# A change to a kernel

A Trainium2 kernel in Tile. Each change is traced through the code before it is run; then its result is given, and at the end why.

## The reference

~~~python
import numpy as np
import jax
import jax.numpy as jnp
def _softmax(x, axis=-1):
    return jax.nn.softmax(x, axis=axis)
def _gelu(x):
    return jax.nn.gelu(x, approximate=True)
def _silu(x):
    return jax.nn.silu(x)
def _sigmoid(x):
    return jax.nn.sigmoid(x)
def _layernorm(x, axis=-1, eps=1e-05):
    m = jnp.mean(x, axis=axis, keepdims=True)
    v = jnp.var(x, axis=axis, keepdims=True)
    return (x - m) / jnp.sqrt(v + eps)
def _scatter_add(tgt, idx, src, axis=0):
    return tgt.at[idx].add(src)
def _segment_sum(src, seg, n):
    return jax.ops.segment_sum(src, seg, n)
kernel_name = 'mk_macaron_d1_jaxref_r8_b32a26'
def setup_inputs(seed: int=0):
    np.random.seed(seed)
    _w = jnp.asarray
    def _L0_attn_setup():
        import jax, jax.numpy as jnp
        import numpy as np
        D_MODEL = 256
        N_HEADS = 16
        HEAD_DIM = D_MODEL // N_HEADS
        ROPE_THETA = 10000.0
        BATCH = 2
        SEQ_LEN = 256
        def _apply_rope(x):
            S = x.shape[2]
            inv_freq = 1.0 / ROPE_THETA ** (jnp.arange(0, HEAD_DIM, 2, dtype=jnp.float32) / HEAD_DIM)
            t = jnp.arange(S, dtype=jnp.float32)
            freqs = jnp.outer(t, inv_freq)
            cos = jnp.cos(freqs)
            sin = jnp.sin(freqs)
            x1 = x[..., 0::2]
            x2 = x[..., 1::2]
            rot = jnp.stack([x1 * cos - x2 * sin, x1 * sin + x2 * cos], axis=-1)
            return rot.reshape(x.shape)
        key = jax.random.key(seed)
        ks = jax.random.split(key, 5)
        scale = 1.0 / np.sqrt(D_MODEL)
        x = jax.random.normal(ks[0], (BATCH, SEQ_LEN, D_MODEL), dtype=jnp.float32)
        Wq = jax.random.normal(ks[1], (D_MODEL, D_MODEL), dtype=jnp.float32) * scale
        Wk = jax.random.normal(ks[2], (D_MODEL, D_MODEL), dtype=jnp.float32) * scale
        Wv = jax.random.normal(ks[3], (D_MODEL, D_MODEL), dtype=jnp.float32) * scale
        Wo = jax.random.normal(ks[4], (D_MODEL, D_MODEL), dtype=jnp.float32) * scale
        return {'x': x, 'Wq': Wq, 'Wk': Wk, 'Wv': Wv, 'Wo': Wo}
    _L0_attn_in = _L0_attn_setup()
    def _L0_ffn_setup():
        import jax, jax.numpy as jnp
        import numpy as np
        EPS = 1e-08
        def _bit_quant(w):
            scale = jnp.maximum(jnp.mean(jnp.abs(w)), EPS)
            w_ternary = jnp.clip(jnp.round(w / scale), -1.0, 1.0)
            return w + jax.lax.stop_gradient(w_ternary - w)
        key = jax.random.key(seed)
        k = jax.random.split(key, 5)
        emb, dff = (256, 1024)
        B, S = (4, 256)
        x = jax.random.normal(k[0], (B, S, emb), dtype=jnp.float32)
        w1 = jax.random.normal(k[1], (dff, emb), dtype=jnp.float32) * 0.02
        b1 = jax.random.normal(k[2], (dff,), dtype=jnp.float32) * 0.02
        w2 = jax.random.normal(k[3], (emb, dff), dtype=jnp.float32) * 0.02
        b2 = jax.random.normal(k[4], (emb,), dtype=jnp.float32) * 0.02
        return {'x': x, 'w1': w1, 'b1': b1, 'w2': w2, 'b2': b2}
    _L0_ffn_in = _L0_ffn_setup()
    _d = {'L0_attn_x': _L0_attn_in['x'], 'L0_attn_Wq': _L0_attn_in['Wq'], 'L0_attn_Wk': _L0_attn_in['Wk'], 'L0_attn_Wv': _L0_attn_in['Wv'], 'L0_attn_Wo': _L0_attn_in['Wo'], 'L0_ffn_w1': _L0_ffn_in['w1'], 'L0_ffn_b1': _L0_ffn_in['b1'], 'L0_ffn_w2': _L0_ffn_in['w2'], 'L0_ffn_b2': _L0_ffn_in['b2']}
    _x0 = _d['L0_attn_x']
    _d['L0_attn_x'] = jax.random.normal(jax.random.fold_in(jax.random.key(seed), 1), (16, 256, 256), dtype=_x0.dtype)
    del _x0
    return _d
def reference(L0_attn_x, L0_attn_Wq, L0_attn_Wk, L0_attn_Wv, L0_attn_Wo, L0_ffn_w1, L0_ffn_b1, L0_ffn_w2, L0_ffn_b2):
    def _L0_attn_ref(x, Wq, Wk, Wv, Wo):
        import jax, jax.numpy as jnp
        import numpy as np
        D_MODEL = 256
        N_HEADS = 16
        HEAD_DIM = D_MODEL // N_HEADS
        ROPE_THETA = 10000.0
        BATCH = 2
        SEQ_LEN = 256
        def _apply_rope(x):
            S = x.shape[2]
            inv_freq = 1.0 / ROPE_THETA ** (jnp.arange(0, HEAD_DIM, 2, dtype=jnp.float32) / HEAD_DIM)
            t = jnp.arange(S, dtype=jnp.float32)
            freqs = jnp.outer(t, inv_freq)
            cos = jnp.cos(freqs)
            sin = jnp.sin(freqs)
            x1 = x[..., 0::2]
            x2 = x[..., 1::2]
            rot = jnp.stack([x1 * cos - x2 * sin, x1 * sin + x2 * cos], axis=-1)
            return rot.reshape(x.shape)
        B, S, _ = x.shape
        q = (x @ Wq.T).reshape(B, S, N_HEADS, HEAD_DIM).transpose(0, 2, 1, 3)
        k = (x @ Wk.T).reshape(B, S, N_HEADS, HEAD_DIM).transpose(0, 2, 1, 3)
        v = (x @ Wv.T).reshape(B, S, N_HEADS, HEAD_DIM).transpose(0, 2, 1, 3)
        q = _apply_rope(q)
        k = _apply_rope(k)
        scores = jnp.einsum('bhqd,bhkd->bhqk', q, k) / np.sqrt(HEAD_DIM).astype(np.float32)
        causal = jnp.tril(jnp.ones((S, S), dtype=bool))
        scores = jnp.where(causal, scores, -jnp.inf)
        attn = jax.nn.softmax(scores, axis=-1)
        out = jnp.einsum('bhqk,bhkd->bhqd', attn, v)
        out = out.transpose(0, 2, 1, 3).reshape(B, S, N_HEADS * HEAD_DIM)
        return out @ Wo.T
    def _L0_ffn_ref(x, w1, b1, w2, b2):
        import jax, jax.numpy as jnp
        import numpy as np
        EPS = 1e-08
        def _bit_quant(w):
            scale = jnp.maximum(jnp.mean(jnp.abs(w)), EPS)
            w_ternary = jnp.clip(jnp.round(w / scale), -1.0, 1.0)
            return w + jax.lax.stop_gradient(w_ternary - w)
        w1q = _bit_quant(w1)
        w2q = _bit_quant(w2)
        h = jnp.einsum('bsd,fd->bsf', x, w1q) + b1
        h = jax.nn.gelu(h, approximate=False)
        return jnp.einsum('bsf,df->bsd', h, w2q) + b2
    x = L0_attn_x
    x = x + 0.5 * _L0_ffn_ref(_layernorm(x, axis=-1), L0_ffn_w1, L0_ffn_b1, L0_ffn_w2, L0_ffn_b2)
    x = x + _L0_attn_ref(_layernorm(x, axis=-1), L0_attn_Wq, L0_attn_Wk, L0_attn_Wv, L0_attn_Wo)
    x = x + 0.5 * _L0_ffn_ref(_layernorm(x, axis=-1), L0_ffn_w1, L0_ffn_b1, L0_ffn_w2, L0_ffn_b2)
    return x
_drawn_inputs = setup_inputs
def setup_inputs(seed=0):
    import zlib
    import numpy as np
    out = dict(_drawn_inputs(seed))
    spreads = {}
    factors = {'L0_attn_Wq': 8.0,
     'L0_attn_Wk': 8.0,
     'L0_attn_Wv': 8.0,
     'L0_attn_Wo': 8.0,
     'L0_ffn_b1': 8.0,
     'L0_ffn_b2': 200.0}
    for name, (base, spread) in spreads.items():
        noise = np.random.default_rng([zlib.crc32(name.encode()), seed]).standard_normal(out[name].shape)
        drawn = base * np.exp(spread * noise) if base else spread * noise
        out[name] = jnp.asarray(drawn.astype(out[name].dtype))
    for name, factor in factors.items():
        out[name] = (out[name] * factor).astype(out[name].dtype)
    return out
~~~

## The kernel

This version passes the check below.

~~~python
from contextlib import ExitStack
import concourse.bass as bass
import concourse.tile as tile
from concourse import mybir
from concourse.masks import make_causal_mask, make_identity
from concourse._compat import with_exitstack
FP = mybir.dt.float32
AF = mybir.ActivationFunctionType
ALU = mybir.AluOpType
AX = mybir.AxisListType
PSUM = bass.MemoryType.PSUM
P = 128
D = 256
KC = D // P
FF = 1024
NFC = FF // P
H = 16
HD = D // H
S = 256
LN_EPS = 1e-5
QUANT_EPS = 1e-8
MASKED = -1e30
@with_exitstack
def kernel_body(
    ctx: ExitStack,
    tc: tile.TileContext,
    x: bass.AP,
    wqkvT: bass.AP,
    woT: bass.AP,
    w1T: bass.AP,
    b1T: bass.AP,
    w2T: bass.AP,
    b2: bass.AP,
    rope_c: bass.AP,
    rope_s: bass.AP,
    out: bass.AP,
):
    nc = tc.nc
    NT = x.shape[0]
    NB = NT // S
    NTILE = NT // P
    BT = 4
    TB = BT * P
    NBLK = NT // TB
    const = ctx.enter_context(tc.tile_pool(name="const", bufs=1))
    state = ctx.enter_context(tc.tile_pool(name="state", bufs=1))
    w1q = const.tile([P, KC, FF], FP, name="w1q")
    w2q = const.tile([P, NFC, D], FP, name="w2q")
    wqkv = const.tile([P, KC, 3 * D], FP, name="wqkv")
    wo = const.tile([P, KC, D], FP, name="wo")
    b1_sb = const.tile([P, NFC], FP, name="b1_sb")
    b2_sb = const.tile([P, D], FP, name="b2_sb")
    cos_sb = const.tile([P, 2, HD], FP, name="cos_sb")
    sin_sb = const.tile([P, 2, HD], FP, name="sin_sb")
    xs = [state.tile([P, BT, D], FP, name=f"x_{i}") for i in range(NBLK)]
    nc.sync.dma_start(out=w1q, in_=w1T.rearrange("(k p) f -> p k f", p=P))
    nc.scalar.dma_start(out=w2q, in_=w2T.rearrange("(k p) d -> p k d", p=P))
    for i in range(NBLK):
        nc.sync.dma_start(
            out=xs[i],
            in_=x[i * TB : (i + 1) * TB, :].rearrange("(n p) d -> p n d", p=P),
        )
    nc.scalar.dma_start(out=b1_sb, in_=b1T)
    nc.scalar.dma_start(out=b2_sb, in_=b2.to_broadcast([P, D]))
    nc.scalar.dma_start(out=wqkv, in_=wqkvT.rearrange("(k p) f -> p k f", p=P))
    nc.scalar.dma_start(out=wo, in_=woT.rearrange("(k p) f -> p k f", p=P))
    nc.scalar.dma_start(out=cos_sb, in_=rope_c.rearrange("(c p) d -> p c d", p=P))
    nc.scalar.dma_start(out=sin_sb, in_=rope_s.rearrange("(c p) d -> p c d", p=P))
    ident = const.tile([P, P], FP, name="ident")
    make_identity(nc, ident)
    averaging = const.tile([P, P], FP, name="averaging")
    nc.gpsimd.memset(averaging, 1.0 / (D * FF))
    eps_sb = const.tile([P, 1], FP, name="eps_sb")
    nc.gpsimd.memset(eps_sb, LN_EPS)
    mask_q = const.tile([P, P], FP, name="mask_q")
    make_causal_mask(nc, mask_q, mask_val=MASKED)
    mask_k = const.tile([P, P], FP, name="mask_k")
    nc.gpsimd.memset(mask_k, 0.0)
    nc.gpsimd.affine_select(
        out=mask_k,
        in_=mask_k,
        compare_op=ALU.is_ge,
        fill=MASKED,
        base=0,
        pattern=[[1, P]],
        channel_multiplier=-1,
    )
    strips = [state.tile([P, 2, 2 * H, 32], FP, name=f"strips_{i}") for i in range(2)]
    vals = [state.tile([P, 2, H, P], FP, name=f"vals_{i}") for i in range(3)]
    def head_columns(t, c, base, n):
        at = t[:, c, :, :]
        return bass.AP(
            tensor=at.tensor, offset=at.offset + base, ap=[at.ap[0], [1024, 2], [144, n], [1, HD]]
        )
    for i in range(2):
        nc.gpsimd.memset(strips[i], 0.0)
        nc.gpsimd.memset(strips[i][:, :, H:, HD : HD + 1], 1.0)
    for v in vals:
        nc.gpsimd.memset(v, 0.0)
        for c in range(2):
            nc.gpsimd.memset(head_columns(v, c, 64, 4), 1.0)
            nc.gpsimd.memset(head_columns(v, c, 512, 4), 1.0)
    mv = [state.tile([P, NTILE, 2], FP, name=f"mv_{i}") for i in range(3)]
    rstd = [state.tile([P, NTILE], FP, name=f"rstd_{i}") for i in range(3)]
    small = ctx.enter_context(tc.tile_pool(name="small", bufs=4))
    def tokens(n):
        return xs[n // BT][:, n % BT, :]
    def stats(ln, n):
        st = small.tile([P, 6], FP, name="st")
        nc.vector.bn_stats(st, tokens(n))
        nc.vector.bn_aggr(mv[ln][:, n, :], st)
    def finish_stats(ln):
        sd = small.tile([P, NTILE], FP, name="sd")
        nc.scalar.activation(sd, mv[ln][:, :, 1], AF.Sqrt, bias=eps_sb)
        nc.vector.reciprocal(rstd[ln], sd)
    def normalize(ln, n, to):
        nc.vector.tensor_scalar(
            to,
            tokens(n),
            mv[ln][:, n, 0:1],
            rstd[ln][:, n : n + 1],
            ALU.subtract,
            ALU.mult,
        )
    with tc.tile_pool(name="quant", bufs=2) as qp, tc.tile_pool(
        name="quant_ps", bufs=2, space=PSUM
    ) as qps:
        for w in (w1q, w2q):
            flat = w.rearrange("p a b -> p (a b)")
            total = small.tile([P, 1], FP, name="total")
            nc.vector.tensor_reduce(total, flat, AX.X, ALU.add, apply_absolute_value=True)
            mean = qps.tile([P, 1], FP, name="mean")
            nc.tensor.matmul(mean, averaging, total, start=True, stop=True)
            half = small.tile([P, 2], FP, name="half")
            nc.vector.tensor_scalar(half[:, 0:1], mean, QUANT_EPS, 0.5, ALU.max, ALU.mult)
            nc.vector.tensor_scalar(half[:, 1:2], mean, QUANT_EPS, -0.5, ALU.max, ALU.mult)
            above = qp.tile([P, KC * FF], FP, name="above")
            nc.vector.tensor_scalar(above, flat, half[:, 0:1], None, ALU.is_gt)
            minus = qp.tile([P, KC * FF], FP, name="minus")
            nc.vector.scalar_tensor_tensor(
                minus, flat, half[:, 1:2], above, ALU.is_lt, ALU.subtract
            )
            nc.vector.tensor_add(minus, minus, flat)
            nc.vector.tensor_sub(flat, flat, minus)
        for n in range(NTILE):
            stats(0, n)
        finish_stats(0)
    def ffn(ln, after):
        with tc.tile_pool(name=f"ffn{ln}", bufs=2) as pool, tc.tile_pool(
            name=f"ffn{ln}_tp", bufs=2, space=PSUM
        ) as ps_t, tc.tile_pool(name=f"ffn{ln}_h", bufs=4, space=PSUM) as ps_h, tc.tile_pool(
            name=f"ffn{ln}_y", bufs=2, space=PSUM
        ) as ps_y:
            def prepare(i):
                xn = pool.tile([P, BT, D], FP, name="xn")
                for t in range(BT):
                    normalize(ln, i * BT + t, xn[:, t, :])
                xnT = pool.tile([P, KC, TB], FP, name="xnT")
                for k in range(KC):
                    tp = ps_t.tile([P, TB], FP, name="tp")
                    for t in range(BT):
                        nc.tensor.transpose(
                            tp[:, t * P : (t + 1) * P], xn[:, t, k * P : (k + 1) * P], ident
                        )
                    nc.vector.tensor_copy(xnT[:, k, :], tp)
                return xnT
            def up(i, xnT):
                hT = pool.tile([P, NFC, TB], FP, name="hT")
                for f in range(NFC):
                    h = ps_h.tile([P, TB], FP, name="h")
                    for k in range(KC):
                        nc.tensor.matmul(
                            h,
                            w1q[:, k, f * P : (f + 1) * P],
                            xnT[:, k, :],
                            start=(k == 0),
                            stop=(k == KC - 1),
                        )
                    nc.scalar.activation(hT[:, f, :], h, AF.Gelu, bias=b1_sb[:, f : f + 1])
                return hT
            def down(i, hT):
                for t in range(BT):
                    y = ps_y.tile([P, D], FP, name="y")
                    for f in range(NFC):
                        nc.tensor.matmul(
                            y,
                            hT[:, f, t * P : (t + 1) * P],
                            w2q[:, f, :],
                            start=(f == 0),
                            stop=(f == NFC - 1),
                        )
                    yb = pool.tile([P, D], FP, name="yb")
                    nc.vector.tensor_add(yb, y, b2_sb)
                    xt = xs[i][:, t, :]
                    nc.vector.scalar_tensor_tensor(xt, yb, 0.5, xt, ALU.mult, ALU.add)
                    after(i, t)
            xnT = prepare(0)
            waiting = None
            for i in range(NBLK):
                hT = up(i, xnT)
                if i + 1 < NBLK:
                    xnT = prepare(i + 1)
                if waiting is not None:
                    down(*waiting)
                waiting = (i, hT)
            down(*waiting)
    ffn(0, lambda i, t: stats(1, i * BT + t))
    finish_stats(1)
    with tc.tile_pool(name="proj", bufs=2) as pp, tc.tile_pool(
        name="heads", bufs=2
    ) as hp, tc.tile_pool(name="probs", bufs=3) as prp, tc.tile_pool(
        name="ps_sc", bufs=2, space=PSUM
    ) as ps_sc, tc.tile_pool(name="ps_av", bufs=2, space=PSUM) as ps_av, tc.tile_pool(
        name="ps_mm", bufs=2, space=PSUM
    ) as ps_mm:
        qT, kT, mT, oT, av = {}, {}, {}, {}, {}
        def project(b):
            xn = pp.tile([P, 2, D], FP, name="xn_a")
            for c in range(2):
                normalize(1, 2 * b + c, xn[:, c, :])
            tp = ps_mm.tile([P, KC, S], FP, name="mm")
            for k in range(KC):
                for c in range(2):
                    nc.tensor.transpose(
                        tp[:, k, c * P : (c + 1) * P], xn[:, c, k * P : (k + 1) * P], ident
                    )
            xnT = pp.tile([P, KC, S], FP, name="xnT_a")
            nc.scalar.copy(xnT, tp)
            for c in range(2):
                qk = ps_mm.tile([P, 2 * H, HD], FP, name="mm")
                v = ps_mm.tile([P, 2, 8, HD], FP, name="mm")
                for to, cols in ((qk, slice(0, 2 * D)), (v, slice(2 * D, 3 * D))):
                    for k in range(KC):
                        nc.tensor.matmul(
                            to,
                            xnT[:, k, c * P : (c + 1) * P],
                            wqkv[:, k, cols],
                            start=(k == 0),
                            stop=(k == KC - 1),
                        )
                t1 = pp.tile([P, 2 * H, HD], FP, name="t1")
                t2 = pp.tile([P, 2 * H, HD], FP, name="t2")
                cos = cos_sb[:, c, :].unsqueeze(1)
                sin = sin_sb[:, c, :].unsqueeze(1)
                nc.vector.tensor_mul(t1, qk, cos.to_broadcast([P, 2 * H, HD]))
                for o in range(2):
                    nc.vector.tensor_mul(
                        t2[:, :, o::2],
                        qk[:, :, 1 - o :: 2],
                        sin[:, :, o::2].to_broadcast([P, 2 * H, HD // 2]),
                    )
                nc.gpsimd.tensor_add(strips[b % 2][:, c, :, 0:HD], t1, t2)
                nc.scalar.copy(head_columns(vals[b % 3], c, 0, 8), v)
        def turn(b, to, first, groups):
            tp = ps_mm.tile([P, 2, S], FP, name="mm")
            for n, g in enumerate(groups):
                for c in range(2):
                    h = first + 4 * g
                    nc.tensor.transpose(
                        tp[:, n, c * P : (c + 1) * P],
                        strips[b % 2][:, c, h : h + 4, :].rearrange("p h d -> p (h d)"),
                        ident,
                    )
            nc.scalar.copy(to[:, groups[0] : groups[-1] + 1, :], tp)
        def turn_all(b):
            qT[b] = hp.tile([P, 4, S], FP, name="qT")
            kT[b] = hp.tile([P, 4, S], FP, name="kT", bufs=3)
            for groups in ((0, 1), (2, 3)):
                turn(b, qT[b], 0, groups)
                turn(b, kT[b], H, groups)
        def turn_max(b, half):
            if half == 0:
                mT[b] = hp.tile([P, 4, S], FP, name="mT")
            turn(b, mT[b], 0, (2 * half, 2 * half + 1))
        def diagonals(sc):
            return sc.rearrange("p h (d w) -> p h d w", w=2 * P)[:, :, :, 0:P]
        def mask_diagonals(sc, mask):
            nc.vector.tensor_add(
                diagonals(sc),
                diagonals(sc),
                mask.unsqueeze(1).unsqueeze(1).to_broadcast([P, 2, 2, P]),
            )
        def maxima(b, p):
            sc = ps_sc.tile([P, 2, 512], FP, name="sc")
            for j in range(2):
                h = 2 * p + j
                rows, g = slice(32 * (h % 4), 32 * (h % 4) + HD), h // 4
                for c in range(2):
                    nc.tensor.matmul(
                        sc[:, j, c * P : c * P + (c + 1) * P],
                        qT[b][rows, g, c * P : (c + 1) * P],
                        kT[b][rows, g, 0 : (c + 1) * P],
                        start=True,
                        stop=True,
                    )
            mask_diagonals(sc, mask_q)
            for c in range(2):
                nc.vector.tensor_reduce(
                    strips[b % 2][:, c, 2 * p : 2 * p + 2, HD],
                    sc[:, :, c * P : c * P + (c + 1) * P],
                    AX.X,
                    ALU.max,
                    negate=True,
                )
        def weights(b, p):
            sc = ps_sc.tile([P, 2, 512], FP, name="sc")
            for j in range(2):
                h = 2 * p + j
                rows, g = slice(32 * (h % 4), 32 * (h % 4) + HD + 1), h // 4
                for c in range(2):
                    nc.tensor.matmul(
                        sc[:, j, c * S : S + c * P],
                        kT[b][rows, g, c * P : (c + 1) * P],
                        mT[b][rows, g, c * P : S],
                        start=True,
                        stop=True,
                    )
            mask_diagonals(sc, mask_k)
            pT = prp.tile([P, 2, S + P], FP, name="pT")
            nc.scalar.activation(pT, sc[:, :, 0 : S + P], AF.Exp, scale=HD**-0.5)
            return pT
        def attend(b, p, pT):
            if p % 2 == 0:
                av[b] = ps_av.tile([P, S], FP, name="av")
            for j in range(2):
                for c in range(2):
                    nc.tensor.matmul(
                        av[b][:, c * P : S],
                        vals[b % 3][:, c, 2 * p + j, :],
                        pT[:, j, c * S : S + c * P],
                        start=(p % 2 == 0 and j == 0 and c == 0),
                        stop=(p % 2 == 1 and j == 1 and c == 1),
                    )
            if p % 2 == 1:
                g = p // 2
                if g == 0:
                    oT[b] = pp.tile([P, KC, S], FP, name="oT")
                own = slice(64 * (g % 2), 64 * (g % 2) + 64)
                other = slice(64 - 64 * (g % 2), 128 - 64 * (g % 2))
                inv = pp.tile([P, S], FP, name="inv")
                nc.vector.reciprocal(inv[own, :], av[b][other, :])
                nc.vector.tensor_mul(oT[b][own, g // 2, :], av[b][own, :], inv[own, :])
        def project_out(b):
            y = ps_mm.tile([P, 2, D], FP, name="mm")
            for c in range(2):
                for k in range(KC):
                    nc.tensor.matmul(
                        y[:, c, :],
                        oT[b][:, k, c * P : (c + 1) * P],
                        wo[:, k, :],
                        start=(k == 0),
                        stop=(k == KC - 1),
                    )
            at = 2 * b % BT
            xt = xs[2 * b // BT][:, at : at + 2, :]
            nc.vector.tensor_add(xt, y, xt)
            for c in range(2):
                stats(2, 2 * b + c)
        NP = H // 2
        project(0)
        turn_all(0)
        waiting = None
        for b in range(NB + 1):
            for p in range(NP):
                pT = weights(b - 1, p) if b > 0 else None
                if b < NB:
                    maxima(b, p)
                if waiting is not None:
                    attend(*waiting)
                waiting = (b - 1, p, pT) if b > 0 else None
                if p == 1 and b > 0:
                    turn_max(b - 1, 1)
                if p == 2:
                    if b > 1:
                        project_out(b - 2)
                    if b + 1 < NB:
                        project(b + 1)
                if p == 5:
                    if b + 1 < NB:
                        turn_all(b + 1)
                    if b < NB:
                        turn_max(b, 0)
        attend(*waiting)
        project_out(NB - 1)
    finish_stats(2)
    def store(i, t):
        if t == BT - 1:
            nc.sync.dma_start(
                out=out[i * TB : (i + 1) * TB, :].rearrange("(n p) d -> p n d", p=P),
                in_=xs[i],
            )
    ffn(2, store)
def _rope_tables():
    import numpy as np
    inv_freq = (
        1.0 / np.float32(10000.0) ** (np.arange(0, HD, 2, dtype=np.float32) / np.float32(HD))
    ).astype(np.float32)
    freqs = np.outer(np.arange(S, dtype=np.float32), inv_freq).astype(np.float32)
    cos, sin = np.cos(freqs), np.sin(freqs)
    c = np.stack([cos, cos], axis=-1).reshape(S, HD)
    s = np.stack([-sin, sin], axis=-1).reshape(S, HD)
    return np.ascontiguousarray(c, np.float32), np.ascontiguousarray(s, np.float32)
def kernel(**inputs):
    import numpy as np
    import concourse.bacc as bacc
    from concourse.bass_utils import run_bass_kernel_spmd
    a = {name: np.asarray(v) for name, v in inputs.items()}
    x = a["L0_attn_x"]
    rope_c, rope_s = _rope_tables()
    arrays = {
        "x": x.reshape(-1, D),
        "wqkvT": np.concatenate(
            [a["L0_attn_Wq"].T, a["L0_attn_Wk"].T, a["L0_attn_Wv"].T], axis=1
        ),
        "woT": a["L0_attn_Wo"].T,
        "w1T": a["L0_ffn_w1"].T,
        "b1T": a["L0_ffn_b1"].reshape(NFC, P).T,
        "w2T": a["L0_ffn_w2"].T,
        "b2": a["L0_ffn_b2"].reshape(1, D),
        "rope_c": rope_c,
        "rope_s": rope_s,
    }
    arrays = {f"in_{name}_dram": np.ascontiguousarray(v) for name, v in arrays.items()}
    nc = bacc.Bacc("TRN2", target_bir_lowering=False, num_devices=1)
    args = [
        nc.dram_tensor(name, v.shape, mybir.dt.from_np(v.dtype), kind="ExternalInput").ap()
        for name, v in arrays.items()
    ]
    args.append(nc.dram_tensor("out_0_dram", (x.shape[0] * S, D), FP, kind="ExternalOutput").ap())
    with tile.TileContext(nc) as tc:
        kernel_body(tc, *args)
    r = run_bass_kernel_spmd(nc, [arrays], core_ids=[0])
    return r.results[0]["out_0_dram"].reshape(x.shape)
~~~

## The check

Each version is built for the chip and then run in the instruction-level simulator with its race detector on. The run must end, and the outputs must be finite and agree with the reference within bounds. A version can fail by a data race, a semaphore race, a deadlock, NaN or inf, wrong values, a read of memory that it has not written, or a refusal by the build. The simulator fills memory that was never written with NaN and refuses most reads of bytes that still belong to an earlier tile. Tile gives a tile its slot at its first write; tiles of one tag take their slots in the order in which the code first writes them, while other ready work may be reordered; a deadlock over slots is found when the kernel is built.

## Change 1, to the kernel above

~~~diff
--- before.py
+++ after.py
@@ -5,6 +5,7 @@
 from concourse.masks import make_causal_mask, make_identity
 from concourse._compat import with_exitstack
 FP = mybir.dt.float32
+FR = mybir.dt.float32r
 AF = mybir.ActivationFunctionType
 ALU = mybir.AluOpType
 AX = mybir.AxisListType
@@ -70,8 +71,6 @@
     make_identity(nc, ident)
     averaging = const.tile([P, P], FP, name="averaging")
     nc.gpsimd.memset(averaging, 1.0 / (D * FF))
-    eps_sb = const.tile([P, 1], FP, name="eps_sb")
-    nc.gpsimd.memset(eps_sb, LN_EPS)
     mask_q = const.tile([P, P], FP, name="mask_q")
     make_causal_mask(nc, mask_q, mask_val=MASKED)
     mask_k = const.tile([P, P], FP, name="mask_k")
@@ -85,21 +84,23 @@
         pattern=[[1, P]],
         channel_multiplier=-1,
     )
+    mask_qr = const.tile([P, 2, P], FR, name="mask_qr")
+    mask_kr = const.tile([P, 2, P], FR, name="mask_kr")
+    for i in range(2):
+        nc.vector.tensor_copy(mask_qr[:, i, :], mask_q)
+        nc.vector.tensor_copy(mask_kr[:, i, :], mask_k)
+    ident_r = const.tile([P, P], FR, name="ident_r")
+    nc.vector.tensor_copy(ident_r, ident)
+    power = const.tile([P, BT], FP, name="power")
+    nc.gpsimd.memset(power, -0.5)
     strips = [state.tile([P, 2, 2 * H, 32], FP, name=f"strips_{i}") for i in range(2)]
-    vals = [state.tile([P, 2, H, P], FP, name=f"vals_{i}") for i in range(3)]
-    def head_columns(t, c, base, n):
-        at = t[:, c, :, :]
-        return bass.AP(
-            tensor=at.tensor, offset=at.offset + base, ap=[at.ap[0], [1024, 2], [144, n], [1, HD]]
-        )
+    vals = [state.tile([P, 2, H, 32], FP, name=f"vals_{i}") for i in range(4)]
     for i in range(2):
         nc.gpsimd.memset(strips[i], 0.0)
         nc.gpsimd.memset(strips[i][:, :, H:, HD : HD + 1], 1.0)
     for v in vals:
         nc.gpsimd.memset(v, 0.0)
-        for c in range(2):
-            nc.gpsimd.memset(head_columns(v, c, 64, 4), 1.0)
-            nc.gpsimd.memset(head_columns(v, c, 512, 4), 1.0)
+        nc.gpsimd.memset(v[:, :, :, HD : HD + 1], 1.0)
     mv = [state.tile([P, NTILE, 2], FP, name=f"mv_{i}") for i in range(3)]
     rstd = [state.tile([P, NTILE], FP, name=f"rstd_{i}") for i in range(3)]
     small = ctx.enter_context(tc.tile_pool(name="small", bufs=4))
@@ -109,10 +110,14 @@
         st = small.tile([P, 6], FP, name="st")
         nc.vector.bn_stats(st, tokens(n))
         nc.vector.bn_aggr(mv[ln][:, n, :], st)
-    def finish_stats(ln):
-        sd = small.tile([P, NTILE], FP, name="sd")
-        nc.scalar.activation(sd, mv[ln][:, :, 1], AF.Sqrt, bias=eps_sb)
-        nc.vector.reciprocal(rstd[ln], sd)
+    def finish_stats(ln, first, n):
+        var = small.tile([P, BT], FP, name="var")
+        nc.gpsimd.tensor_scalar(
+            var[:, 0:n], mv[ln][:, first : first + n, 1], LN_EPS, 1.0, ALU.add, ALU.mult
+        )
+        nc.gpsimd.tensor_tensor(
+            rstd[ln][:, first : first + n], var[:, 0:n], power[:, 0:n], ALU.pow
+        )
     def normalize(ln, n, to):
         nc.vector.tensor_scalar(
             to,
@@ -142,9 +147,6 @@
             )
             nc.vector.tensor_add(minus, minus, flat)
             nc.vector.tensor_sub(flat, flat, minus)
-        for n in range(NTILE):
-            stats(0, n)
-        finish_stats(0)
     def ffn(ln, after):
         with tc.tile_pool(name=f"ffn{ln}", bufs=2) as pool, tc.tile_pool(
             name=f"ffn{ln}_tp", bufs=2, space=PSUM
@@ -152,6 +154,10 @@
             name=f"ffn{ln}_y", bufs=2, space=PSUM
         ) as ps_y:
             def prepare(i):
+                if ln == 0:
+                    for t in range(BT):
+                        stats(0, i * BT + t)
+                    finish_stats(0, i * BT, BT)
                 xn = pool.tile([P, BT, D], FP, name="xn")
                 for t in range(BT):
                     normalize(ln, i * BT + t, xn[:, t, :])
@@ -204,17 +210,21 @@
                     down(*waiting)
                 waiting = (i, hT)
             down(*waiting)
-    ffn(0, lambda i, t: stats(1, i * BT + t))
-    finish_stats(1)
+    def after_first(i, t):
+        stats(1, i * BT + t)
+        if t == BT - 1:
+            finish_stats(1, i * BT, BT)
+    ffn(0, after_first)
     with tc.tile_pool(name="proj", bufs=2) as pp, tc.tile_pool(
         name="heads", bufs=2
-    ) as hp, tc.tile_pool(name="probs", bufs=3) as prp, tc.tile_pool(
+    ) as hp, tc.tile_pool(name="probs", bufs=4) as prp, tc.tile_pool(
         name="ps_sc", bufs=2, space=PSUM
-    ) as ps_sc, tc.tile_pool(name="ps_av", bufs=2, space=PSUM) as ps_av, tc.tile_pool(
-        name="ps_mm", bufs=2, space=PSUM
+    ) as ps_sc, tc.tile_pool(name="ps_av", bufs=1, space=PSUM) as ps_av, tc.tile_pool(
+        name="ps_mm", bufs=3, space=PSUM
     ) as ps_mm:
-        qT, kT, mT, oT, av = {}, {}, {}, {}, {}
-        def project(b):
+        xnT, qT, kT, mT, av, o, oT = {}, {}, {}, {}, {}, {}, {}
+        pT = {}
+        def turn_x(b):
             xn = pp.tile([P, 2, D], FP, name="xn_a")
             for c in range(2):
                 normalize(1, 2 * b + c, xn[:, c, :])
@@ -224,33 +234,33 @@
                     nc.tensor.transpose(
                         tp[:, k, c * P : (c + 1) * P], xn[:, c, k * P : (k + 1) * P], ident
                     )
-            xnT = pp.tile([P, KC, S], FP, name="xnT_a")
-            nc.scalar.copy(xnT, tp)
-            for c in range(2):
-                qk = ps_mm.tile([P, 2 * H, HD], FP, name="mm")
-                v = ps_mm.tile([P, 2, 8, HD], FP, name="mm")
-                for to, cols in ((qk, slice(0, 2 * D)), (v, slice(2 * D, 3 * D))):
-                    for k in range(KC):
-                        nc.tensor.matmul(
-                            to,
-                            xnT[:, k, c * P : (c + 1) * P],
-                            wqkv[:, k, cols],
-                            start=(k == 0),
-                            stop=(k == KC - 1),
-                        )
-                t1 = pp.tile([P, 2 * H, HD], FP, name="t1")
-                t2 = pp.tile([P, 2 * H, HD], FP, name="t2")
-                cos = cos_sb[:, c, :].unsqueeze(1)
-                sin = sin_sb[:, c, :].unsqueeze(1)
-                nc.vector.tensor_mul(t1, qk, cos.to_broadcast([P, 2 * H, HD]))
-                for o in range(2):
-                    nc.vector.tensor_mul(
-                        t2[:, :, o::2],
-                        qk[:, :, 1 - o :: 2],
-                        sin[:, :, o::2].to_broadcast([P, 2 * H, HD // 2]),
-                    )
-                nc.gpsimd.tensor_add(strips[b % 2][:, c, :, 0:HD], t1, t2)
-                nc.scalar.copy(head_columns(vals[b % 3], c, 0, 8), v)
+            xnT[b] = pp.tile([P, KC, S], FP, name="xnT_a")
+            nc.scalar.copy(xnT[b], tp)
+        def project(b, c):
+            qk = ps_mm.tile([P, 2 * H, HD], FP, name="mm")
+            v = ps_mm.tile([P, H, HD], FP, name="mm")
+            for to, cols in ((qk, slice(0, 2 * D)), (v, slice(2 * D, 3 * D))):
+                for k in range(KC):
+                    nc.tensor.matmul(
+                        to,
+                        xnT[b][:, k, c * P : (c + 1) * P],
+                        wqkv[:, k, cols],
+                        start=(k == 0),
+                        stop=(k == KC - 1),
+                    )
+            t1 = pp.tile([P, 2 * H, HD], FP, name="t1")
+            t2 = pp.tile([P, 2 * H, HD], FP, name="t2")
+            cos = cos_sb[:, c, :].unsqueeze(1)
+            sin = sin_sb[:, c, :].unsqueeze(1)
+            nc.vector.tensor_mul(t1, qk, cos.to_broadcast([P, 2 * H, HD]))
+            for i in range(2):
+                nc.vector.tensor_mul(
+                    t2[:, :, i::2],
+                    qk[:, :, 1 - i :: 2],
+                    sin[:, :, i::2].to_broadcast([P, 2 * H, HD // 2]),
+                )
+            nc.gpsimd.tensor_add(strips[b % 2][:, c, :, 0:HD], t1, t2)
+            nc.scalar.copy(vals[b % 4][:, c, :, 0:HD], v)
         def turn(b, to, first, groups):
             tp = ps_mm.tile([P, 2, S], FP, name="mm")
             for n, g in enumerate(groups):
@@ -262,84 +272,107 @@
                         ident,
                     )
             nc.scalar.copy(to[:, groups[0] : groups[-1] + 1, :], tp)
-        def turn_all(b):
-            qT[b] = hp.tile([P, 4, S], FP, name="qT")
-            kT[b] = hp.tile([P, 4, S], FP, name="kT", bufs=3)
-            for groups in ((0, 1), (2, 3)):
-                turn(b, qT[b], 0, groups)
-                turn(b, kT[b], H, groups)
+        def turn_qk(b, half):
+            if half == 0:
+                qT[b] = hp.tile([P, 4, S], FP, name="qT")
+                kT[b] = hp.tile([P, 4, S], FP, name="kT", bufs=3)
+            groups = (2 * half, 2 * half + 1)
+            turn(b, qT[b], 0, groups)
+            turn(b, kT[b], H, groups)
         def turn_max(b, half):
             if half == 0:
                 mT[b] = hp.tile([P, 4, S], FP, name="mT")
             turn(b, mT[b], 0, (2 * half, 2 * half + 1))
-        def diagonals(sc):
-            return sc.rearrange("p h (d w) -> p h d w", w=2 * P)[:, :, :, 0:P]
-        def mask_diagonals(sc, mask):
-            nc.vector.tensor_add(
-                diagonals(sc),
-                diagonals(sc),
-                mask.unsqueeze(1).unsqueeze(1).to_broadcast([P, 2, 2, P]),
+        def diagonals(t):
+            return t.rearrange("p h (d w) -> p h d w", w=2 * P)[:, :, :, 0:P]
+        def scores(bw, pw, bm, pm):
+            w = ps_sc.tile([P, 2, 512], FP, name="sc_w", bufs=1) if bw is not None else None
+            m = ps_sc.tile([P, 2, 512], FP, name="sc_m", bufs=1) if bm is not None else None
+            for c in range(2):
+                for j in range(2):
+                    if w is not None:
+                        h = 2 * pw + j
+                        rows, g = slice(32 * (h % 4), 32 * (h % 4) + HD + 1), h // 4
+                        nc.tensor.matmul(
+                            w[:, j, c * S : S + c * P],
+                            kT[bw][rows, g, c * P : (c + 1) * P],
+                            mT[bw][rows, g, c * P : S],
+                            start=(c == 0),
+                            stop=False,
+                        )
+                    if m is not None:
+                        h = 2 * pm + j
+                        rows, g = slice(32 * (h % 4), 32 * (h % 4) + HD), h // 4
+                        nc.tensor.matmul(
+                            m[:, j, c * P : c * P + (c + 1) * P],
+                            qT[bm][rows, g, c * P : (c + 1) * P],
+                            kT[bm][rows, g, 0 : (c + 1) * P],
+                            start=(c == 0),
+                            stop=False,
+                        )
+            for t, mask in ((m, mask_qr), (w, mask_kr)):
+                for j in range(2 if t is not None else 0):
+                    nc.tensor.matmul(
+                        diagonals(t)[:, j, :, :], ident_r, mask, start=False, stop=True
+                    )
+            if m is not None:
+                for c in range(2):
+                    nc.vector.tensor_reduce(
+                        strips[bm % 2][:, c, 2 * pm : 2 * pm + 2, HD],
+                        m[:, :, c * P : c * P + (c + 1) * P],
+                        AX.X,
+                        ALU.max,
+                        negate=True,
+                    )
+            if w is not None:
+                t = prp.tile([P, 2, S + P], FP, name="pT")
+                nc.scalar.activation(t, w[:, :, 0 : S + P], AF.Exp, scale=HD**-0.5)
+                pT[bw, pw] = t
+        def attend(b, g):
+            if g % 2 == 0:
+                av[b] = ps_av.tile([P, 2, S], FP, name="av")
+            for c in range(2):
+                for r in range(4):
+                    nc.tensor.matmul(
+                        av[b][32 * r : 32 * r + 32, g % 2, c * P : S],
+                        vals[b % 4][:, c, 4 * g + r, :],
+                        pT[b, 2 * g + r // 2][:, r % 2, c * S : S + c * P],
+                        start=(c == 0),
+                        stop=(c == 1),
+                    )
+            if g % 2 == 1:
+                avs = pp.tile([P, 2, S], FP, name="avs")
+                nc.scalar.copy(avs, av[b])
+                av[b] = avs
+        def divide(b, half):
+            if half == 0:
+                o[b] = pp.tile([P, 2, H, HD], FP, name="o")
+            tp = ps_mm.tile([P, 2, 8, 32], FP, name="mm")
+            for c in range(2):
+                for n in range(2):
+                    nc.tensor.transpose(
+                        tp[:, c, 4 * n : 4 * n + 4, :].rearrange("p h d -> p (h d)"),
+                        av[b][:, n, c * P : (c + 1) * P],
+                        ident,
+                    )
+            inv = pp.tile([P, 2, 8, 1], FP, name="inv")
+            nc.vector.reciprocal(inv, tp[:, :, :, HD : HD + 1])
+            nc.vector.tensor_mul(
+                o[b][:, :, 8 * half : 8 * half + 8, :],
+                tp[:, :, :, 0:HD],
+                inv.to_broadcast([P, 2, 8, HD]),
             )
-        def maxima(b, p):
-            sc = ps_sc.tile([P, 2, 512], FP, name="sc")
-            for j in range(2):
-                h = 2 * p + j
-                rows, g = slice(32 * (h % 4), 32 * (h % 4) + HD), h // 4
+        def turn_out(b):
+            tp = ps_mm.tile([P, KC, S], FP, name="mm")
+            for k in range(KC):
                 for c in range(2):
-                    nc.tensor.matmul(
-                        sc[:, j, c * P : c * P + (c + 1) * P],
-                        qT[b][rows, g, c * P : (c + 1) * P],
-                        kT[b][rows, g, 0 : (c + 1) * P],
-                        start=True,
-                        stop=True,
-                    )
-            mask_diagonals(sc, mask_q)
-            for c in range(2):
-                nc.vector.tensor_reduce(
-                    strips[b % 2][:, c, 2 * p : 2 * p + 2, HD],
-                    sc[:, :, c * P : c * P + (c + 1) * P],
-                    AX.X,
-                    ALU.max,
-                    negate=True,
-                )
-        def weights(b, p):
-            sc = ps_sc.tile([P, 2, 512], FP, name="sc")
-            for j in range(2):
-                h = 2 * p + j
-                rows, g = slice(32 * (h % 4), 32 * (h % 4) + HD + 1), h // 4
-                for c in range(2):
-                    nc.tensor.matmul(
-                        sc[:, j, c * S : S + c * P],
-                        kT[b][rows, g, c * P : (c + 1) * P],
-                        mT[b][rows, g, c * P : S],
-                        start=True,
-                        stop=True,
-                    )
-            mask_diagonals(sc, mask_k)
-            pT = prp.tile([P, 2, S + P], FP, name="pT")
-            nc.scalar.activation(pT, sc[:, :, 0 : S + P], AF.Exp, scale=HD**-0.5)
-            return pT
-        def attend(b, p, pT):
-            if p % 2 == 0:
-                av[b] = ps_av.tile([P, S], FP, name="av")
-            for j in range(2):
-                for c in range(2):
-                    nc.tensor.matmul(
-                        av[b][:, c * P : S],
-                        vals[b % 3][:, c, 2 * p + j, :],
-                        pT[:, j, c * S : S + c * P],
-                        start=(p % 2 == 0 and j == 0 and c == 0),
-                        stop=(p % 2 == 1 and j == 1 and c == 1),
-                    )
-            if p % 2 == 1:
-                g = p // 2
-                if g == 0:
-                    oT[b] = pp.tile([P, KC, S], FP, name="oT")
-                own = slice(64 * (g % 2), 64 * (g % 2) + 64)
-                other = slice(64 - 64 * (g % 2), 128 - 64 * (g % 2))
-                inv = pp.tile([P, S], FP, name="inv")
-                nc.vector.reciprocal(inv[own, :], av[b][other, :])
-                nc.vector.tensor_mul(oT[b][own, g // 2, :], av[b][own, :], inv[own, :])
+                    nc.tensor.transpose(
+                        tp[:, k, c * P : (c + 1) * P],
+                        o[b][:, c, 8 * k : 8 * k + 8, :].rearrange("p h d -> p (h d)"),
+                        ident,
+                    )
+            oT[b] = pp.tile([P, KC, S], FP, name="oT")
+            nc.scalar.copy(oT[b], tp)
         def project_out(b):
             y = ps_mm.tile([P, 2, D], FP, name="mm")
             for c in range(2):
@@ -356,33 +389,56 @@
             nc.vector.tensor_add(xt, y, xt)
             for c in range(2):
                 stats(2, 2 * b + c)
-        NP = H // 2
-        project(0)
-        turn_all(0)
-        waiting = None
-        for b in range(NB + 1):
-            for p in range(NP):
-                pT = weights(b - 1, p) if b > 0 else None
-                if b < NB:
-                    maxima(b, p)
-                if waiting is not None:
-                    attend(*waiting)
-                waiting = (b - 1, p, pT) if b > 0 else None
-                if p == 1 and b > 0:
-                    turn_max(b - 1, 1)
-                if p == 2:
-                    if b > 1:
-                        project_out(b - 2)
-                    if b + 1 < NB:
-                        project(b + 1)
-                if p == 5:
-                    if b + 1 < NB:
-                        turn_all(b + 1)
-                    if b < NB:
-                        turn_max(b, 0)
-        attend(*waiting)
-        project_out(NB - 1)
-    finish_stats(2)
+            finish_stats(2, 2 * b, 2)
+        def turn_of(b, p):
+            up, now, past, last = (n if 0 <= n < NB else None for n in (b + 1, b, b - 1, b - 2))
+            if p == 0:
+                if last is not None:
+                    attend(last, 3)
+                if past is not None:
+                    turn_max(past, 1)
+            if p == 1:
+                if last is not None:
+                    divide(last, 1)
+                if up is not None:
+                    turn_x(up)
+            if p == 2:
+                if last is not None:
+                    turn_out(last)
+                if past is not None:
+                    attend(past, 0)
+            if p == 3 and up is not None:
+                project(up, 0)
+            if p == 4:
+                if past is not None:
+                    attend(past, 1)
+                if last is not None:
+                    project_out(last)
+            if p == 5:
+                if past is not None:
+                    divide(past, 0)
+                if up is not None:
+                    project(up, 1)
+            if p == 6:
+                if past is not None:
+                    attend(past, 2)
+                if now is not None:
+                    turn_max(now, 0)
+                if up is not None:
+                    turn_qk(up, 0)
+            if p == 7 and up is not None:
+                turn_qk(up, 1)
+        turn_x(0)
+        for c in range(2):
+            project(0, c)
+        for half in range(2):
+            turn_qk(0, half)
+        for b in range(NB + 2):
+            for p in range(H // 2):
+                bw, bm = (n if 0 <= n < NB else None for n in (b - 1, b))
+                if bw is not None or bm is not None:
+                    scores(bw, p, bm, p ^ 1)
+                turn_of(b, p)
     def store(i, t):
         if t == BT - 1:
             nc.sync.dma_start(
~~~

### Trace

1. The diff, in order.
   - `FR` is added. `eps_sb` goes. `mask_qr`, `mask_kr` [P,2,P] and `ident_r` are FR constants; `power` [P,4] holds -0.5.
   - `vals` becomes four [P,2,16,32] tiles with a ones column at 16.
   - `finish_stats(ln, first, n)` moves to GpSimd with add and pow; its calls move into `prepare`, `after_first` and `project_out`.
   - Pools: pT gets 4 slots, `ps_av` 1, `ps_mm` 3; `sc_w` and `sc_m` one each.
   - `project` splits into `turn_x` and `project(b, c)`. `scores` merges the two score functions and masks by matmul. `attend` writes 32-partition outputs. `divide` and `turn_out` are new. The main loop is rescheduled through `turn_of`.

2. Space. `sc_w` and `sc_m` are [P,2,512] fp32, 4 KiB, two banks each, one slot each: 4 banks. `av` [P,2,256] is 2 KiB: 1 bank. Every `mm` tile is at most 512 fp32, so 3 banks. The sum is 8 of 8. In SBUF `vals` falls from 3×16 KiB to 4×4 KiB, and the additions (3 KiB of masks and identity, avs, o, one more pT) total less than the saving.

3. Statistics. Is `rstd` written before `normalize` reads it? For ln 0, `prepare(i)` runs four `stats` and `finish_stats(0, i*BT, BT)` before `normalize`, and xs[i] is updated only by `down(i)` later. For ln 1, `after_first` closes each block at t=3, before `turn_x` is written. For ln 2, `project_out(b)` closes tiles 2b and 2b+1; all 16 batches precede `ffn(2, store)`. The value is ((var+1e-5)·1)^-0.5, the same quantity as before. Operands are SBUF, legal for GpSimd. The Trainium skill does not say whether pow runs there; no printed line contradicts it.

4. Mask geometry. `diagonals(t)[:, j, :, :]` is columns 0:128 and 256:384 of bank j. For m, c=1 writes 128:384 with keys 0..255, so its diagonal block is 256:384. For w, c=0 writes 0:256 and c=1 writes 256:384, diagonals at 0 and 256. Both match, and the moving operand [P,2,128] has the output's shape. `ident_r.T @ mask` gives the mask itself; -1e30 times 1 plus zeros stays finite. The FR tiles come from `tensor_copy` with an FR output.

5. Written bits in `scores`. Does `start=(c == 0)` lose data? Each j owns one 2 KiB bank and outputs cover 128 partitions. The c=0 start clears that bank. The c=1 matmul, without start, finds its disjoint columns (128:384 for m, 256:384 for w) clear and overwrites. The mask matmul then meets set bits on both diagonals and adds. This is the overwrite-or-add rule the Trainium skill's PSUM page gives. The readers take 0:384, all written.

6. Row tiles. At p=0, w uses heads 0,1 on rows 0 and 32; m with p^1=1 uses heads 2,3 on rows 64 and 96. Four row tiles, four distinct banks, so no two of them share one; both c steps of a bank keep the same row tile. The mask matmul then writes that bank with K=128. Can it overlap a 32-row matmul still in flight there? It needs all four row groups, including the one the earlier matmul occupies, and the Trainium skill's TensorE page has matmuls starting and completing in program order. The recorded collision is between different row tiles of one tiling mode, which this pair is not. It remains the least comfortable access.

7. `attend`. Head 4g+r takes `pT[b, 2*g + r//2]`, index r%2: 2(2g+r//2)+r%2 = 4g+r, correct. Output is partitions 32r:32r+32. The c loop is outside, so four groups are open in one bank, but each lies in its own quadrant, and a start clears only bank × written quadrants. c=0 writes 256 columns; c=1 adds at 128:256 from pT columns 256:384. At odd g the start clears bits over the even half, whose sums are complete; data stays. Different column tiles may share a bank.

8. pT slots. For batch b, pass b+1: attend 0 at p=2 frees 0,1; attend 1 at p=4 frees 2,3; attend 2 at p=6; attend 3 at p=0 of pass b+2, after that pass's pT 0 is written. Live at once: at most three (for example 6,7 and the new 0). Writing pT 4 needs slot 0, whose reader was issued at p=2. No wait points forward.

9. Strips, turns and maxima. Maxima go 1,0,3,2,5,4,7,6, so heads 0–7 are done at p=3 and `turn_max(now, 0)` at p=6 is in time. `turn_max(past, 1)` at p=0 of the next pass follows all maxima and precedes weights of heads 8–15 at p=4. `project(up, 0)` at p=3 overwrites strips[(b-1)%2], last read by that p=0 turn. qT with 2 slots: qT[b+2] is first written at p=6 of pass b+1, after qT[b]'s last use in pass b. kT[b] lives through pass b+1, where kT[b+2] is the third slot. mT alternates two. `vals[b % 4]` is last read in pass b+2 and rewritten in pass b+3.

10. `divide` and after. `av[b]` becomes the SBUF copy `avs` at odd g (p=4, and p=0 of the following pass); `divide` reads it at p=5 and p=1. Transposes give [token, 4 heads×32]; column 16 is the softmax sum, written by the ones column, and heads 8·half+4n+r land in order. Rows 17–31 are zeros from the memset, not unwritten. The single `av` bank is rewritten at p=6 and p=2, after each copy. `turn_out` at p=2 follows `divide(last, 1)` at p=1; `project_out` at p=4 reads oT.

11. Ends. Pass 0 has up=1, past and last None; batch 0 is prepared before the loop. Pass 16 has bm None, bw=15. Pass 17 has only last=15: attend 3, divide, turn_out, project_out. All 16 outputs are added to xs. Removed `eps_sb` and `head_columns` have no remaining user.

12. Weighing. No fault followed from the printed lines. The riskiest new access is the full-array mask matmul accumulating into a bank just written by a 32-row matmul. It is closed by `start=False` onto set bits together with in-order matmul completion. Pow on GpSimd is the other residue. The forecast is a pass.

Verdict before the run: it passes the check (chance of passing: 77 in 100).

### Result

The version passed the check. It also gave the right result on a Trainium2 chip.

## Why change 1 passed

A near version produced NaN or inf:

~~~text
NonfiniteError: dt.float32@sc_w_1442_set:[[1024, 128], [512, 2], [1, 384]]_acted has 98 nonfinite elements, 0.09969075520833333%
~~~

From that version to this one:

~~~diff
--- before.py
+++ after.py
@@ -74,7 +74,20 @@
     mask_q = const.tile([P, P], FP, name="mask_q")
     make_causal_mask(nc, mask_q, mask_val=MASKED)
-    mask_r = const.tile([P, 2, P], FR, name="mask_r")
+    mask_k = const.tile([P, P], FP, name="mask_k")
+    nc.gpsimd.memset(mask_k, 0.0)
+    nc.gpsimd.affine_select(
+        out=mask_k,
+        in_=mask_k,
+        compare_op=ALU.is_ge,
+        fill=MASKED,
+        base=0,
+        pattern=[[1, P]],
+        channel_multiplier=-1,
+    )
+    mask_qr = const.tile([P, 2, P], FR, name="mask_qr")
+    mask_kr = const.tile([P, 2, P], FR, name="mask_kr")
     for i in range(2):
-        nc.vector.tensor_copy(mask_r[:, i, :], mask_q)
+        nc.vector.tensor_copy(mask_qr[:, i, :], mask_q)
+        nc.vector.tensor_copy(mask_kr[:, i, :], mask_k)
     ident_r = const.tile([P, P], FR, name="ident_r")
     nc.vector.tensor_copy(ident_r, ident)
@@ -286,5 +299,5 @@
                             mT[bw][rows, g, c * P : S],
                             start=(c == 0),
-                            stop=(c == 1),
+                            stop=False,
                         )
                     if m is not None:
@@ -298,9 +311,10 @@
                             stop=False,
                         )
+            for t, mask in ((m, mask_qr), (w, mask_kr)):
+                for j in range(2 if t is not None else 0):
+                    nc.tensor.matmul(
+                        diagonals(t)[:, j, :, :], ident_r, mask, start=False, stop=True
+                    )
             if m is not None:
-                for j in range(2):
-                    nc.tensor.matmul(
-                        diagonals(m)[:, j, :, :], ident_r, mask_r, start=False, stop=True
-                    )
                 for c in range(2):
                     nc.vector.tensor_reduce(
@@ -312,17 +326,6 @@
                     )
             if w is not None:
-                t = prp.tile([P, 2, 512], FP, name="pT")
-                nc.scalar.activation(
-                    t[:, :, 0 : S + P], w[:, :, 0 : S + P], AF.Exp, scale=HD**-0.5
-                )
-                nc.gpsimd.affine_select(
-                    out=diagonals(t),
-                    in_=diagonals(t),
-                    compare_op=ALU.is_ge,
-                    fill=0.0,
-                    base=0,
-                    pattern=[[0, 2], [0, 2], [1, P]],
-                    channel_multiplier=-1,
-                )
+                t = prp.tile([P, 2, S + P], FP, name="pT")
+                nc.scalar.activation(t, w[:, :, 0 : S + P], AF.Exp, scale=HD**-0.5)
                 pT[bw, pw] = t
         def attend(b, g):
~~~

In `scores`, w holds score minus row maximum: the ones column in the k half of `strips` meets the negated maximum at `HD` in `mT`. That maximum is reduced from m after `mask_qr` is added, so it covers causal keys only. A future key on a diagonal block can exceed it, and nothing bounds the difference. `Wq` and `Wk` are each scaled by 8, so scores grow 64 times. With `scale=HD**-0.5`, which is 0.25, a difference above about 355 overflows fp32 in `AF.Exp`.

Here the loop over `((m, mask_qr), (w, mask_kr))` adds -1e30 to w's future keys before the activation, so their exponentials are 0. The add works because each c=0 `start` clears the bank and both c steps set the bits, so the `start=False` mask matmul accumulates, as the PSUM skill page states.

The near version masked only m, ran `AF.Exp` on raw w, and zeroed future keys afterwards with `affine_select`. Its message names the activated `sc_w` tile: 98 nonfinite of 128×2×384 = 98304 elements, 0.0997%. The check stopped there, before the fill could matter. The rule comes from the message and the code: an activation's results must be finite too. The near version on a chip: not run.

The trace in hindsight. The forecast was right. Steps 4 and 5 decided it: the mask lands on the right diagonals and is added onto set bits. Neither step asked why it must come before `AF.Exp`; "-1e30 times 1 plus zeros stays finite" covers the mask product, not the overflow of unmasked future keys, so the real risk was closed without being named.

Step 2 is false in one figure: "3 KiB of masks and identity". `mask_qr` and `mask_kr` are 1 KiB each and `ident_r` 0.5 KiB per partition, 2.5 KiB in all; the conclusion stands.

Step 3's pow on GpSimd was left open; the build and the correct chip result settle it for this kernel. Step 6's full-array mask matmul after 32-row matmuls also gave right values on the chip.

To carry over. When a causal mask moves relative to an exponential whose subtracted maximum covers only the unmasked keys, check that masked entries are pushed down before the exponential; zeroing them afterwards leaves an overflow that the finite check meets first.
